# A change to a kernel

A Trainium2 kernel in raw Bass. Each change is traced through the code before it is run; then its result is given, and at the end why.

## The inputs

From the reference program:

~~~python
kernel_name = 'mk_prb_d2_jaxref_r8_1ff470'
~~~

The reference program's inputs, by name, type and shape:

~~~text
L0_attn_x: float32 [32, 256, 128]
L0_attn_Wq: float32 [128, 128]
L0_attn_bq: float32 [128]
L0_attn_Wk: float32 [128, 128]
L0_attn_bk: float32 [128]
L0_attn_Wv: float32 [128, 128]
L0_attn_bv: float32 [128]
L0_attn_Wo: float32 [128, 128]
L0_attn_bo: float32 [128]
L0_attn_g: float32 [16]
L0_attn_Wg1: float32 [64, 128]
L0_attn_bg1: float32 [64]
L0_attn_Wg2: float32 [16, 64]
L0_attn_bg2: float32 [16]
L0_ffn_Wr1: float32 [128, 32]
L0_ffn_br1: float32 [32]
L0_ffn_Wr2: float32 [32, 8]
L0_ffn_br2: float32 [8]
L0_ffn_Ws1: float32 [128, 512]
L0_ffn_bs1: float32 [512]
L0_ffn_Ws2: float32 [512, 128]
L0_ffn_bs2: float32 [128]
L0_ffn_We1: float32 [8, 128, 512]
L0_ffn_be1: float32 [8, 512]
L0_ffn_We2: float32 [8, 512, 128]
L0_ffn_be2: float32 [8, 128]
L1_attn_A_re: float32 [128, 64]
L1_attn_A_im: float32 [128, 64]
L1_attn_log_dt: float32 [128]
L1_attn_C_re: float32 [128, 64]
L1_attn_C_im: float32 [128, 64]
L1_attn_D: float32 [128]
L1_attn_W_out: float32 [128, 256]
L1_attn_b_out: float32 [256]
L1_attn_gamma: float32 [128]
L1_attn_beta: float32 [128]
L1_ffn_attn_nw: float32 [128]
L1_ffn_attn_nb: float32 [128]
L1_ffn_wg: float32 [128, 8]
L1_ffn_inter_w: float32 [8, 128, 512]
L1_ffn_inter_b: float32 [8, 512]
L1_ffn_output_w: float32 [8, 512, 128]
L1_ffn_output_b: float32 [8, 128]
L1_ffn_res_inter_w: float32 [128, 512]
L1_ffn_res_inter_b: float32 [512]
L1_ffn_res_output_w: float32 [512, 128]
L1_ffn_res_output_b: float32 [128]
L1_ffn_res_coef: float32 [128, 2]
~~~

## The kernel

This version passes the check below. Parts that the changes do not touch are left out, as marked.

~~~python
from contextlib import ExitStack, contextmanager
import numpy as np
import concourse.bass as bass
from concourse import mybir
F32 = mybir.dt.float32
F16 = mybir.dt.float16
ALU = mybir.AluOpType
ACT = mybir.ActivationFunctionType
AX = mybir.AxisListType
P = 128
B, T, D = 32, 256, 128
TOKENS = B * T
TILES = TOKENS // P
H, DK = 16, 8
HG = 64
E = 8
EA = E + 1
INTER = 512
KI = INTER // P
CAP = TOKENS // E
R1 = 32
NS = 64
GROUP = 4
GROUPS = TILES // GROUP
GN = GROUP * P
STACK = 4 * DK
VW = 32
PAIRS = H // 2
LOW = 16
CH = 16
KPAD = P + T
WCOLS = 32
LOT = 256
LOTS = (2 * TOKENS // LOT + E, TOKENS // LOT)
UNROLL = 4
PACK = INTER + KI * D + KI
ROW_ID, ROW_DW, ROW_W2, ROW_E1 = D, D + 1, D + 2, D + 3
ROW = D + 4
TINY = 1e-24
NEWTON = 3
ROOT_STEPS = 4 + 3 * NEWTON
EPS = 1e-5
EPS_NW = 1e-12
C_ID, C_TRI, C_JREV, C_LAG, C_MASK = 0, 128, 256, 264, 296
C_COUNT = C_MASK + 128
C_TOKEN = C_COUNT + 72
C_TABLE1 = C_TOKEN + 64
C_END = C_TABLE1 + 32
R_BQKV, R_BOUT, R_GAMMA, R_BETA = 0, 384, 640, 768
R_END = 896
class Chain:
    def __init__(self, engine, sem, first=0):
        self.engine, self.sem, self.first, self.n = engine, sem, first, 0
    def did(self, instruction):
        instruction.then_inc(self.sem, 1)
        self.n += 1
    def settle(self):
        self.engine.wait_ge(self.sem, self.first + self.n)
    def link(self, instruction):
        self.did(instruction)
        self.settle()
@contextmanager
def stage(nc, prefix, names):
    sems = {n: nc.alloc_semaphore(prefix + n) for n in names}
    with nc.Block() as block:
        yield sems, block
    nc.clear_and_free_semaphores(list(sems.values()))
    nc.all_engine_barrier()
def wait_from(engine, sem, value):
# ... lines 70 to 88 stand in the diff
            return ctx.enter_context(nc.sbuf_tensor(name, shape, dt))
        ps = ctx.enter_context(nc.psum_tensor("ps", [P, 8, 512], F32))
        stream = sb("stream", [P, TILES, D])
        xT = sb("xT", [P, TOKENS])
        cst = sb("cst", [P, C_END])
        rows = sb("rows", [P, R_END])
        ident16 = sb("ident16", [P, P], F16)
        weights = sb("weights", [P, TILES, WCOLS])
        power = sb("power", [P, 4 * H])
        post = sb("post", [P, 1])
        rowbuf = sb("rowbuf", [P, TILES, ROW])
        slots = sb("slots", [P, 2, TILES], mybir.dt.int32)
        table = sb("table", [P, LOTS[0]])
        table_int = sb("table_int", [P, LOTS[0]], mybir.dt.int32)
        slot_dram = [nc.dram_tensor(f"slots{i}", [(LOTS[i] * LOT + i * TOKENS), ROW], F32).ap() for i in range(2)]
        y_dram = [nc.dram_tensor(f"y{i}", [3 * TOKENS + LOTS[i] * LOT, D], F32).ap() for i in range(2)]
        kernel_dram = nc.dram_tensor("conv_kernel", [P, KPAD], F32).ap()
        ident = cst[:, C_ID:C_ID + P]
        m = dict(ps=ps, stream=stream, xT=xT, cst=cst, rows=rows, ident=ident, ident16=ident16,
                 weights=weights, power=power, post=post, kernel_dram=kernel_dram, rowbuf=rowbuf, slots=slots, table=table, table_int=table_int,
                 slot_dram=slot_dram, y_dram=y_dram, xn=rowbuf[:, :, 0:D])
        load_all(nc, a, m)
        conv_kernel(nc, a, m)
        with ExitStack() as layer:
            m["hsum"] = layer.enter_context(nc.sbuf_tensor("hsum", [HG, B], F32))
            m["gate"] = layer.enter_context(nc.sbuf_tensor("gate", [P, B], F32))
            norm_and_router(nc, a, m)
            top2(nc, a, m)
            attention(nc, a, m)
        grouped(nc, a, m, 0)
        shared(nc, a, m, 0)
        convolve(nc, a, m)
        glu_and_norm(nc, a, m)
        norm_and_gate1(nc, a, m)
        top1(nc, a, m)
        scatter1(nc, m)
        grouped(nc, a, m, 1)
        shared(nc, a, m, 1, out.rearrange("(t p) d -> p t d", p=P))
def load_all(nc, a, m):
    with nc.semaphore("loaded") as loaded, nc.Block() as block:
        @block.sync
        def _(sp):
            sp.dma_start(m["cst"][:, :], a["cst"]).then_inc(loaded, 16)
            sp.dma_start(m["rows"][:, :], a["rows"]).then_inc(loaded, 16)
            sp.dma_start(m["stream"][:, :, :], a["x"].rearrange("(t p) d -> p t d", p=P)).then_inc(loaded, 16)
            sp.wait_ge(loaded, 48)
        @block.vector
# ... lines 136 to 139 left out
def conv_kernel(nc, a, m):
    ps, cst, ident = m["ps"], m["cst"], m["ident"]
# ... lines 142 to 147 left out
    with ExitStack() as ctx:
# ... lines 149 to 161 left out
        sem, block = ctx.enter_context(stage(nc, "k_",
            ("loaded", "dt", "args", "expo", "sine", "pair", "turned", "copied", "product", "taps",
# ... lines 164 to 167 left out
        lag = cst[:, C_LAG:C_LAG + L2].unsqueeze(2).broadcast_to([P, L2, NS])
# ... lines 169 to 179 left out
        def _(act):
            act.wait_ge(sem["loaded"], 16)
# ... lines 182 to 187 left out
            for q in range(L2 // 4):
                act.wait_ge(sem["turned"], q + 1)
                k = 4 * q % LOW
                act.copy(pairT[:, 4 * q // LOW, :, k:k + 4].rearrange("p h l -> p l h"),
                         ps[:, q % 2, :].rearrange("p (l h) -> p l h", l=4)).then_inc(sem["copied"], 1)
        @block.vector
        def _(dve):
# ... lines 195 to 205 left out
            tt(decay[:, :, :], dre.unsqueeze(1).broadcast_to([P, L2, NS]), lag, ALU.mult).then_inc(sem["args"], 1)
            c.link(tt(phase[:, :, :], dim.unsqueeze(1).broadcast_to([P, L2, NS]), lag, ALU.mult))
# ... lines 208 to 264 left out
        def _(pe):
            pe.wait_ge(sem["pair"], 1)
            for q in range(L2 // 4):
# ... lines 268 to 272 left out
                ins.then_inc(sem["turned"], 1)
# ... lines 274 to 281 left out
def norm_and_router(nc, a, m):
    ps, stream, xT, ident = m["ps"], m["stream"], m["xT"], m["ident"]
    with ExitStack() as ctx:
# ... lines 285 to 288 left out
        bias = sb("b_router", [HG, 2])
# ... lines 290 to 296 left out
        sem, block = ctx.enter_context(stage(nc, "n_",
            ("loaded", "ones", "cleaned", "zeroed", "cleared", "numbered", "blanked0", "blanked1", "kept", "xn_ready", "turned", "xT_ready", "hidden_ready", "relu_ready", "gelu_done",
                "logits_ready", "logits_copied", "stats", "moments", "raised", "rstd")))
        chunks = [(i, k) for i in range(2) for k in range(LOTS[i] * LOT // (16 * P))]
        @block.sync
        def _(sp):
            sp.dma_start(w[:, :], a["w_router"]).then_inc(sem["loaded"], 16)
            sp.dma_start(wr2[:, :], a["wr2"]).then_inc(sem["loaded"], 16)
            sp.dma_start(bias[:, :], a["b_router"]).then_inc(sem["loaded"], 16)
            sp.wait_ge(sem["zeroed"], 1)
            for k in range(TOKENS // (16 * P)):
                sp.dma_start(m["y_dram"][1][16 * P * k:16 * P * (k + 1), :].rearrange("(p j) d -> p j d", p=P),
                             blank[:, 0, :, 0:D]).then_inc(sem["cleared"], 16)
            for n, (i, k) in enumerate(chunks):
                sp.wait_ge(sem["numbered"], n + 1)
                sp.dma_start(m["slot_dram"][i][16 * P * k:16 * P * (k + 1), :].rearrange("(p j) d -> p j d", p=P),
                             blank[:, n % 2, :, :]).then_inc(sem[f"blanked{n % 2}"], 16)
            sp.wait_ge(sem["cleared"], 16 * (TOKENS // (16 * P)))
            for u in range(2):
                sp.wait_ge(sem[f"blanked{u}"], 16 * len(chunks[u::2]))
        @block.gpsimd
        def _(pool):
            pool.wait_ge(sem["zeroed"], 1)
            for n, (i, k) in enumerate(chunks):
                if n >= 2:
                    pool.wait_ge(sem[f"blanked{n % 2}"], 16 * (n // 2))
                pool.iota(blank[:, n % 2, :, ROW_ID], pattern=[[1, 16]], base=2 * TOKENS + 16 * P * k,
                          channel_multiplier=16, allow_small_or_imprecise_dtypes=True).then_inc(sem["numbered"], 1)
            def root(g, u):
                inverse_root(pool, sem, g, rstd[:, u], m["power"])
            def keep(g, u):
                pool.wait_ge(sem["xn_ready"], g + 1)
                pool.tensor_copy(m["xn"][:, bass.ds(g * GROUP, GROUP), :], xn[:, u, :, :])\
                    .then_inc(sem["kept"], 1)
            staggered(pool, [(root, 0), (keep, 1)])
        @block.vector
        def _(dve):
            dve.memset(hidden[R1:R1 + 1, :, :], 1.0).then_inc(sem["ones"], 1)
            dve.memset(blank[:, :, :, :], 0.0).then_inc(sem["cleaned"], 1)
            dve.wait_ge(sem["cleaned"], 1)
            dve.memset(blank[:, :, :, ROW_E1:ROW], -1.0).then_inc(sem["zeroed"], 1)
            def measure(g, u):
                moments(dve, sem, g, stream, g * GROUP, stats[:, u], mv[:, u], rstd[:, u], m["post"], EPS)
            def normalise(g, u):
                dve.wait_ge(sem["rstd"], g + 1)
                wait_from(dve, sem["turned"], g - 1)
                wait_from(dve, sem["kept"], g - 1)
                for k in range(GROUP):
                    ins = dve.tensor_scalar(xn[:, u, k, :], tile_of(stream, g * GROUP + k),
                                            mv[:, u, k, 0:1], rstd[:, u, k:k + 1], ALU.subtract, ALU.mult)
                ins.then_inc(sem["xn_ready"], 1)
            def take_logits(g, u):
                dve.wait_ge(sem["logits_ready"], g + 1)
# ... lines 350 to 356 stand in the diff
            pe.wait_ge(sem["ones"], 1)
            def turn(g, u):
                pe.wait_ge(sem["xn_ready"], g + 1)
                wait_from(pe, sem["xT_ready"], g - 1)
                for k in range(GROUP):
                    ins = pe.transpose(ps[:, u, P * k:P * k + P], xn[:, u, k, :], ident)
                ins.then_inc(sem["turned"], 1)
            def make_hidden(g, u):
                pe.wait_ge(sem["xT_ready"], g + 1)
                wait_from(pe, sem["gelu_done"], g - 1)
                xg = xT[:, bass.ds(g * GN, GN)]
                pe.matmul(ps[0:R1, 2 + u, :], w[:, 0:R1], xg, start=True, stop=True)
                pe.matmul(ps[0:HG, 4 + u, :], w[:, R1:R1 + HG], xg, start=True, stop=True)\
                  .then_inc(sem["hidden_ready"], 1)
            def make_logits(g, u):
                pe.wait_ge(sem["relu_ready"], g + 1)
                wait_from(pe, sem["logits_copied"], g - 1)
                for k in range(GROUP):
                    ins = pe.matmul(ps[:, 6 + u, E * k:E * k + E], hidden[:, u, P * k:P * k + P], wr2[:, :],
                                    start=True, stop=True)
                ins.then_inc(sem["logits_ready"], 1)
            staggered(pe, [(turn, 0), (make_hidden, 1), (make_logits, 2)])
        @block.scalar
        def _(act):
            act.wait_ge(sem["loaded"], 48)
            def take_xT(g, u):
                act.wait_ge(sem["turned"], g + 1)
                act.copy(xT[:, bass.ds(g * GN, GN)], ps[:, u, :]).then_inc(sem["xT_ready"], 1)
            def activate(g, u):
                act.wait_ge(sem["hidden_ready"], g + 1)
                wait_from(act, sem["logits_ready"], g - 1)
                act.activation(hidden[0:R1, u, :], ps[0:R1, 2 + u, :], ACT.Relu, bias=bias[0:R1, 0:1])\
                   .then_inc(sem["relu_ready"], 1)
                for j in range(2):
                    ins = act.activation(junk[:, 2 * u + j, :], ps[0:HG, 4 + u, T * j:T * j + T], ACT.Gelu,
                                         bias=bias[:, 1:2],
                                         accum_out=m["hsum"][:, bass.ds(g * 2 + j, 1)])
                ins.then_inc(sem["gelu_done"], 1)
            staggered(act, [(take_xT, 0), (activate, 1)])
def first_of(c, dve, mask, value, best, tmp, jrev):
    wide = lambda t: t.unsqueeze(2).broadcast_to([P, TILES, E])
    c.link(dve.tensor_reduce(best[:, :], value[:, :, :], AX.X, ALU.max))
    c.link(dve.tensor_tensor(mask[:, :, :], value[:, :, :], wide(best[:, :]), ALU.is_equal))
    c.link(dve.tensor_tensor(mask[:, :, :], mask[:, :, :], jrev, ALU.mult))
    c.link(dve.tensor_reduce(tmp[:, :], mask[:, :, :], AX.X, ALU.max))
    c.link(dve.tensor_tensor(mask[:, :, :], jrev, wide(tmp[:, :]), ALU.is_equal))
# ... lines 403 to 410 left out
def top2(nc, a, m):
    ps, cst, weights = m["ps"], m["cst"], m["weights"]
    with ExitStack() as ctx:
# ... lines 414 to 423 left out
        before = sb("before2", [P, E, TILES])
        lots = sb("lots", [P, 4, E])
        reached = sb("reached", [P, LOTS[0], E])
        sem, block = ctx.enter_context(stage(nc, "t_",
            ("loaded", "args", "expo", "gate", "gated", "mask", "counts", "chain")))
# ... lines 429 to 435 left out
        def _(pe):
            pe.wait_ge(sem["loaded"], 32)
            pe.matmul(ps[:, 0, 0:B], wg2[:, :], m["hsum"][:, :], start=True, stop=True).then_inc(sem["gate"], 1)
            count(pe, m, sem, chosen, ones)
        @block.scalar
        def _(act):
            act.wait_ge(sem["loaded"], 32)
            act.wait_ge(sem["gate"], 1)
            act.activation(m["gate"][:, :], ps[:, 0, 0:B], ACT.Sigmoid, bias=gb[:, 0:1], scale=1.0 / T)
# ... lines 445 to 448 left out
            act.activation(v[2][:, :], v[2][:, :], ACT.Exp, scale=0.5).then_inc(sem["expo"], 1)
        @block.vector
        def _(dve):
# ... lines 452 to 472 left out
            places(c, dve, ps, ones, before, place, lots[:, 0, :])
            size, end, start, tmp = (lots[:, k, :] for k in range(4))
            c.link(ts(tmp, size, 1.0 / LOT, 0.5 - 0.5 / LOT, ALU.mult, ALU.add))
# ... lines 476 to 479 left out
            c.link(dve.scalar_tensor_tensor(place[:, :, :], start.unsqueeze(1).broadcast_to([P, TILES, E]),
                                            float(LOT), place[:, :, :], ALU.mult, ALU.add))
# ... lines 482 to 496 left out
def attention(nc, a, m):
    ps, stream, xT, ident, ident16 = m["ps"], m["stream"], m["xT"], m["ident"], m["ident16"]
    with ExitStack() as ctx:
# ... lines 500 to 503 left out
        xs = sb("xs", [P, T])
# ... lines 505 to 515 left out
        sem, block = ctx.enter_context(stage(nc, "a_",
            ("loaded", "v_zero", "v_ready", "xs_ready", "projected", "qkv_ready", "squared", "summed", "norms", "highs", "normal", "turned",
# ... lines 518 to 520 left out
        def take_stack(copy, which, par):
            copy(stackT[which][:, par, :, :], xb[:, which, :].bitcast(F16).rearrange("p (g t) -> p g t", t=T))\
                .then_inc(sem["stackT_ready"], 1)
        def over_batches(engine, body):
            body(0, 0)
            with engine.Fori(0, B // 2 - 1) as i:
# ... lines 527 to 535 left out
        def _(pe):
            def project(b):
                pe.wait_ge(sem["xs_ready"], b + 1)
                for t in range(2):
                    ins = pe.matmul(xb[:, t, 0:3 * D], xs[:, P * t:P * t + P], wqkv[:, :], start=True, stop=True)
                ins.then_inc(sem["projected"], 1)
            def turn_stacks(b):
# ... lines 543 to 551 left out
                ins.then_inc(sem["turned"], 1)
            def score(b, par, p):
# ... lines 554 to 556 left out
                for kt in range(2):
                    for j in range(2):
                        g, r = divmod(2 * p + j, 4)
                        rows = slice(32 * r, 32 * r + 32)
                        ins = pe.matmul(ps[:, 2 * (p % 2) + j, kt * T:kt * T + T],
                                        stackT[1][rows, par, g, kt * P:kt * P + P],
                                        stackT[0][rows, par, g, :], start=True, stop=True,
# ... lines 564 to 616 left out
            pe.wait_ge(sem["loaded"], 32)
# ... lines 618 to 626 left out
        def _(act):
            def slice_x(b):
                wait_from(act, sem["projected"], b)
                act.copy(xs[:, :], xT[:, bass.ds(b * T, T)]).then_inc(sem["xs_ready"], 1)
            def take_k(b, par):
                act.wait_ge(sem["turned"], b + 1)
                take_stack(act.copy, 1, par)
            def body(b, par):
                for p in range(PAIRS):
# ... lines 636 to 641 left out
                    act.activation(probs[:, p % 2, :, :, :].rearrange("p j k t -> p j (k t)"),
                                   ps[:, 2 * (p % 2):2 * (p % 2) + 2, :], ACT.Exp,
                                   scale=DK ** -0.5).then_inc(sem["probs"], 1)
# ... lines 645 to 657 left out
        def _(dve):
            def take_qkv(b, par):
                dve.wait_ge(sem["projected"], b + 1)
                wait_from(dve, sem["pv"], (b - 1) * PAIRS)
                rows = m["rows"]
                wide = rows[:, R_BQKV:R_BQKV + 2 * D].unsqueeze(1).broadcast_to([P, 2, 2 * D])
                dve.tensor_tensor(qk[:, :, :], xb[:, :, 0:2 * D], wide, ALU.add)
                for t in range(2):
                    ins = dve.tensor_tensor(
                        vext[:, par, t, :, 0:DK],
                        xb[:, t, 2 * D:3 * D].rearrange("p (h d) -> p h d", d=DK),
                        rows[:, R_BQKV + 2 * D:R_BQKV + 3 * D].rearrange("p (h d) -> p h d", d=DK), ALU.add)
# ... lines 670 to 684 left out
            def split(b):
                dve.wait_ge(sem["normal"], b + 1)
                wait_from(dve, sem["turned"], b)
# ... lines 688 to 703 left out
            def take_stacks(b, par):
                dve.wait_ge(sem["turned"], b + 1)
# ... lines 706 to 711 left out
            def normalise(b):
# ... lines 713 to 720 left out
            def gate(b):
                dve.wait_ge(sem["on_turned"], b + 1)
                dve.tensor_scalar(onT[:, :], xb[:, 0, 0:T], m["gate"][:, bass.ds(b, 1)], None, ALU.mult)\
                   .then_inc(sem["onT_ready"], 1)
            def add(b):
                dve.wait_ge(sem["mixed"], b + 1)
                s = stream[:, bass.ds(2 * b, 2), :]
                dve.tensor_tensor(s, s, xb[:, 1, 0:T].rearrange("p (t d) -> p t d", d=D), ALU.add)\
                   .then_inc(sem["added"], 1)
            def body(b, par):
# ... lines 731 to 734 left out
                if not first:
                    normalise(b - 1)
# ... lines 737 to 760 left out
            normalise(B - 1)
            gate(B - 1)
            add(B - 1)
def count(pe, m, sem, chosen, ones):
# ... lines 765 to 767 left out
    pe.matmul(m["ps"][:, 2, :], ones[:, :], flat, start=True, stop=True).then_inc(sem["counts"], 1)
# ... lines 769 to 771 left out
        ins = dve.tensor_tensor_scan(before[:, e, :], ones[:, 0:TILES], totals[:, e, :], 0.0, ALU.mult, ALU.add)
    c.link(ins)
    c.link(dve.tensor_copy(total, before[:, :, TILES - 1]))
    c.link(dve.tensor_tensor(before[:, :, :], before[:, :, :], totals, ALU.subtract))
    c.link(dve.tensor_tensor(place[:, :, :], ps[:, 1, :].rearrange("p (t e) -> p t e", e=E),
                             before[:, :, :].rearrange("p e t -> p t e"), ALU.add))
def scatter_tile(pool, m, layer, tile, choice):
    where = m["slots"][:, choice, tile:tile + 1]
    return pool.indirect_dma_start(m["slot_dram"][layer], bass.IndirectOffsetOnAxis(ap=where, axis=0),
                                   m["rowbuf"][:, tile, :], None)
def scatter1(nc, m):
    with nc.semaphore("scattered1") as scattered, nc.Block() as block:
        @block.gpsimd
        def _(pool):
            for t in range(TILES):
                scatter_tile(pool, m, 1, t, 0).then_inc(scattered, 16)
            pool.wait_ge(scattered, 16 * TILES)
def grouped(nc, a, m, layer):
    ps, ident = m["ps"], m["ident"]
    lots = LOTS[layer]
    act_func = (ACT.Silu, ACT.Gelu_apprx_tanh)[layer]
    HALVES = LOT // P
    with ExitStack() as ctx:
        def sb(name, shape, dt=F32):
            return ctx.enter_context(nc.sbuf_tensor(f"{name}_{layer}", shape, dt))
        packs = sb("packs", [P, E, PACK])
        own = sb("own", [P, UNROLL, PACK])
        nwb = sb("nwb_g", [P, 2])
        rows = sb("slot_rows", [P, UNROLL, HALVES, ROW])
        xs = sb("slot_x", [P, 2, LOT])
        hidden = sb("slot_h", [P, 2, KI, LOT])
        first = sb("first", [P, UNROLL, HALVES])
        weight = sb("weight", [P, UNROLL, HALVES])
        where = sb("where", [P, UNROLL, HALVES], mybir.dt.int32)
        y = sb("slot_y", [P, UNROLL, HALVES, D])
        sem, block = ctx.enter_context(stage(nc, f"r{layer}_",
            ["loaded", "own_ready", "turned", "x_ready", "upped", "hidden_ready", "downed",
                "first_ready", "picked", "weight_ready", "y_ready", "y_seen", "y_free"]
               + [f"rows{j}" for j in range(UNROLL)] + [f"sent{j}" for j in range(UNROLL)]))
        slots = m["slot_dram"][layer][0:lots * LOT, :].rearrange("(t p j) d -> p t (j d)", p=P, j=HALVES)
        @block.sync
        def _(sp):
            sp.dma_start(packs[:, :, :], a[f"experts{layer}"][:, 0:E, :]).then_inc(sem["loaded"], 16)
            sp.dma_start(nwb[:, :], a["nwb"]).then_inc(sem["loaded"], 16)
            with sp.Fori(0, lots // UNROLL) as i:
                for j in range(UNROLL):
                    sp.wait_ge(sem["downed"], i * UNROLL + j + 1)
# ... lines 819 to 834 stand in the diff
                dve.wait_ge(sem["first_ready"], t + 1)
                dve.scalar_tensor_tensor(where[:, j, :], first[:, j, :], -float(TOKENS), rows[:, j, :, ROW_ID],
                                         ALU.mult, ALU.add)
                dve.tensor_tensor(weight[:, j, :], first[:, j, :], rows[:, j, :, ROW_DW], ALU.mult)\
                    .then_inc(sem["picked"], 1)
# ... lines 840 to 891 stand in the diff
                for k in range(KI):
                    ins = pe.matmul(ps[:, 2 * (j % 2) + k // 2, (k % 2) * LOT:(k % 2) * LOT + LOT],
# ... lines 894 to 901 stand in the diff
                    for k in range(KI):
                        n = INTER + D * k
# ... lines 904 to 949 stand in the diff
    choices = 2 - layer
    with ExitStack() as ctx:
        def sb(name, shape, dt=F32):
            return ctx.enter_context(nc.sbuf_tensor(f"{name}_{layer}", shape, dt))
        pack = sb("pack", [P, PACK])
        out_bias = sb("out_bias", [P, GN])
        hidden = sb("h", [P, 2, KI, GN])
        ws = sb("ws", [P, 2, P])
        wsT = sb("wsT", [P, 2, P])
        routed = sb("routed", [P, 2, choices, GROUP, D])
        stats, mv, rstd = sb("stats_n", [P, 2, GROUP, 6]), sb("mv_n", [P, 2, GROUP, 2]), sb("rstd_n", [P, 2, GROUP])
        sem, block = ctx.enter_context(stage(nc, f"e{layer}_",
            ("loaded", "upped", "hidden_ready", "downed", "ws_ready", "ws_turned", "wsT_ready", "summed",
                "added", "chain", "routed0", "routed1", "stats", "moments", "raised", "rstd", "added_seen", "stored")))
        y = m["y_dram"][layer][0:choices * TOKENS, :].rearrange("(c t p) d -> c p t d", c=choices, p=P)
        @block.sync
        def _(sp):
            sp.dma_start(pack[:, :], a[f"experts{layer}"][:, E, :]).then_inc(sem["loaded"], 16)
            sp.dma_start(out_bias[:, :], a[f"out_bias{layer}"]).then_inc(sem["loaded"], 16)
            def load_routed(g, u):
                sp.wait_ge(sem["summed"], g + 1)
                for c in range(choices):
                    sp.dma_start(routed[:, u, c, :, :], y[c][:, bass.ds(g * GROUP, GROUP), :])\
                      .then_inc(sem[f"routed{u}"], 16)
            def store(g, u):
                sp.wait_ge(sem["added"], g + 2)
                sp.dma_start(out[:, bass.ds(g * GROUP, GROUP), :], stream[:, bass.ds(g * GROUP, GROUP), :])\
                  .then_inc(sem["stored"], 16)
            if layer == 0:
                staggered(sp, [(load_routed, 0)])
            else:
                staggered(sp, [(load_routed, 0), (store, 2)])
                sp.wait_ge(sem["stored"], 16 * GROUPS)
        @block.gpsimd
        def _(pool):
            def gather_weights(g, u):
                pool.wait_ge(sem["ws_turned"], g + 1)
                pool.tensor_copy(ws[:, u, :], weights[:, bass.ds(g * GROUP, GROUP), :].rearrange(
                    "p k e -> p (k e)")).then_inc(sem["ws_ready"], 1)
            def root(g, u):
                inverse_root(pool, sem, g, rstd[:, u], m["power"])
            staggered(pool, [(gather_weights, 0)] if layer else [(gather_weights, 0), (root, 1)])
        @block.tensor
        def _(pe):
            pe.wait_ge(sem["loaded"], 32)
            pe.sem_inc(sem["ws_turned"], 2)
            pe.sem_inc(sem["downed"], 2)
            def make_hidden(g, half):
                for k in range(KI):
                    pe.wait_ge(sem["hidden_ready"], g * KI + k + 1)
                    pe.matmul(ps[:, k, :], pack[:, P * k:P * k + P], xT[:, bass.ds(g * GN, GN)],
                              start=True, stop=True).then_inc(sem["upped"], 1)
# ... lines 1002 to 1005 left out
            def make_out(g, half):
                pe.wait_ge(sem["hidden_ready"], g * KI + 2 * KI)
                pe.wait_ge(sem["summed"], g + 1)
                for t in range(GROUP):
                    for k in range(KI):
                        n = INTER + D * k
                        pe.matmul(ps[:, 4 + half, P * t:P * t + P], hidden[:, half, k, P * t:P * t + P],
                                  pack[:, n:n + D], start=(k == 0), stop=(k == KI - 1))
                pe.wait_ge(sem["wsT_ready"], g + 2)
                pe.wait_ge(sem["added"], g + 1)
                pe.matmul(ps[:, 6, :], wsT[:, half, :], out_bias[:, :], start=True, stop=True)\
                  .then_inc(sem["downed"], 1)
            with pe.Fori(0, GROUPS // 2) as i:
                make_hidden(i * 2, 0)
                turn_weights(i * 2, 0)
                make_hidden(i * 2 + 1, 1)
                make_out(i * 2, 0)
                turn_weights(i * 2 + 1, 1)
                make_out(i * 2 + 1, 1)
        @block.scalar
        def _(act):
            act.wait_ge(sem["loaded"], 32)
            act.sem_inc(sem["hidden_ready"], KI)
            with act.Fori(0, GROUPS // 2) as i:
                for half in range(2):
                    g = i * 2 + half
                    act.wait_ge(sem["downed"], g + 1)
                    for k in range(KI):
                        act.wait_ge(sem["upped"], g * KI + k + 1)
                        act.activation(hidden[:, half, k, :], ps[:, k, :], act_func,
                                       bias=pack[:, PACK - KI + k:PACK - KI + k + 1])\
                           .then_inc(sem["hidden_ready"], 1)
        @block.vector
        def _(dve):
            dve.sem_inc(sem["summed"], 2)
            dve.sem_inc(sem["added"], 1)
            dve.sem_inc(sem["wsT_ready"], 1)
            def add_all(g, u):
                tiles = stream[:, bass.ds(g * GROUP, GROUP), :]
# ... lines 1045 to 1053 left out
                for k in range(GROUP):
                    tile = tile_of(stream, g * GROUP + k)
                    ins = dve.scalar_tensor_tensor(
                        tile, ps[:, 4 + u, P * k:P * k + P],
                        weights[:, bass.ds(g * GROUP + k, 1), E:E + 1].rearrange("p k e -> p (k e)"),
# ... lines 1059 to 1063 left out
            def measure(g, u):
                dve.wait_ge(sem["added"], g + 2)
                dve.sem_inc(sem["added_seen"], 1)
                moments(dve, sem, g, stream, g * GROUP, stats[:, u], mv[:, u], rstd[:, u], m["post"], EPS)
            def normalise(g, u):
# ... lines 1069 to 1072 left out
            staggered(dve, [(add_all, 0)] if layer else [(normalise, 2), (measure, 1), (add_all, 0)])
def tile_of(t, k):
    return t[:, bass.ds(k, 1), :].rearrange("p k d -> p (k d)")
def moments(dve, sem, g, source, first, stats, mv, rstd, post, eps):
    for k in range(GROUP):
        ins = dve.bn_stats(stats[:, k, :], tile_of(source, first + k))
# ... lines 1079 to 1082 left out
        ins = dve.bn_aggr(mv[:, k, :], stats[:, k, :])
# ... lines 1084 to 1086 left out
def inverse_roots(c, x, guess, root):
    dve, bits = c.engine, mybir.dt.int32
# ... lines 1089 to 1093 left out
    for _ in range(NEWTON):
# ... lines 1095 to 1100 left out
def convolve(nc, a, m):
    ps, xn, ident = m["ps"], m["xn"], m["ident"]
    y = m["xT"][:, :].rearrange("p (t h) -> p t h", h=D)
    QUADS = CH // 4
    with ExitStack() as ctx:
# ... lines 1106 to 1108 left out
        sem, block = ctx.enter_context(stage(nc, "c_",
            ("loaded0", "loaded1", "xc_ready", "convolved", "yb_ready", "turned", "placed")))
        @block.sync
        def _(sp):
            for q in range(D // CH):
                sp.wait_ge(sem["convolved"], q + 1)
                src = bass.AP(m["kernel_dram"].tensor, q * (CH * KPAD), [[1, P], [KPAD, CH], [1, T]])
                sp.dma_start(toeplitz[:, q % 2, :, :], src).then_inc(sem[f"loaded{q % 2}"], 16)
        @block.gpsimd
        def _(pool):
            with pool.Fori(0, D // CH // 2) as i:
                for u in range(2):
                    q = i * 2 + u
                    pool.wait_ge(sem["convolved"], q + 1)
                    for t in range(2):
                        ins = pool.tensor_copy(
                            xc[:, u, :, t, :],
                            xn[:, t::2, bass.ds(q * CH, CH)].rearrange("p b c -> p c b"))
                    ins.then_inc(sem["xc_ready"], 1)
        @block.tensor
        def _(pe):
            pe.sem_inc(sem["convolved"], 2)
            pe.sem_inc(sem["turned"], 1)
            with pe.Fori(0, D // CH // 2) as i:
                for u in range(2):
# ... lines 1134 to 1153 left out
                    ins.then_inc(sem["turned"], 1)
        @block.scalar
        def _(act):
            act.sem_inc(sem["yb_ready"], 1)
            with act.Fori(0, D // CH // 2) as i:
                for u in range(2):
                    q = i * 2 + u
                    act.wait_ge(sem["convolved"], q + 3)
                    act.wait_ge(sem["turned"], q + 1)
                    act.copy(yb[:, :, :], ps[:, 2 * u:2 * u + 2, :].rearrange(
                        "p k (j t) -> p (k j) t", t=T)[:, :, ::-1]).then_inc(sem["yb_ready"], 1)
        @block.vector
        def _(dve):
            dve.sem_inc(sem["placed"], 1)
            with dve.Fori(0, D // CH) as q:
                dve.wait_ge(sem["turned"], q + 2)
                for t in range(2):
                    ins = dve.tensor_copy(y[:, t::2, bass.ds(q * CH, CH)].rearrange("p b c -> p c b"),
                                          ps[:, 4 + t, :].rearrange("p (c b) -> p c b", b=B))
                ins.then_inc(sem["placed"], 1)
def glu_and_norm(nc, a, m):
    ps, stream, ident, rows = m["ps"], m["stream"], m["ident"], m["rows"]
    y = m["xT"][:, :].rearrange("p (t h) -> p t h", h=D)
    with ExitStack() as ctx:
# ... lines 1178 to 1185 left out
        sem, block = ctx.enter_context(stage(nc, "g_",
            ("loaded", "staged", "turned", "yT_ready", "projected", "biased", "tanh", "gated", "stats", "moments", "raised", "rstd",
                "shifted", "scaled")))
        wide = lambda first, n: rows[:, first:first + n].unsqueeze(1).broadcast_to([P, GROUP, n])
# ... lines 1190 to 1193 left out
        def _(pool):
            def shift(g, u):
                tiles = stream[:, bass.ds(g * GROUP, GROUP), :]
# ... lines 1197 to 1199 left out
            staggered(pool, [(shift, 0), (root, 1)])
        @block.tensor
        def _(pe):
            pe.wait_ge(sem["loaded"], 16)
            def turn(g, u):
                pe.wait_ge(sem["staged"], g + 1)
                wait_from(pe, sem["yT_ready"], g - 1)
                for k in range(GROUP):
                    ins = pe.transpose(ps[:, u, P * k:P * k + P], ys[:, u, k, :], ident)
                ins.then_inc(sem["turned"], 1)
# ... lines 1210 to 1216 left out
            staggered(pe, [(turn, 0), (project, 1)])
        @block.scalar
        def _(act):
            def fix(g, u):
                wait_from(act, sem["turned"], g - 1)
                act.copy(ys[:, u, :, :], y[:, bass.ds(g * GROUP, GROUP), :]).then_inc(sem["staged"], 1)
            def take_yT(g, u):
                act.wait_ge(sem["turned"], g + 1)
                wait_from(act, sem["projected"], g - 1)
                act.activation(yT[:, u, :], ps[:, u, :], ACT.Gelu_apprx_tanh).then_inc(sem["yT_ready"], 1)
            def gate(g, u):
                act.wait_ge(sem["biased"], g + 1)
                act.activation(glu[:, u, :, D:2 * D], glu[:, u, :, D:2 * D], ACT.Tanh, scale=0.5)\
                   .then_inc(sem["tanh"], 1)
            staggered(act, [(fix, 0), (take_yT, 1), (gate, 2)])
        @block.vector
        def _(dve):
# ... lines 1234 to 1246 left out
            def normalise(g, u):
                dve.wait_ge(sem["rstd"], g + 1)
                for k in range(GROUP):
                    ins = dve.scalar_tensor_tensor(z[:, u, k, :], glu[:, u, k, 0:D], mv[:, u, k, 0:1],
                                                   rows[:, R_GAMMA:R_GAMMA + D], ALU.subtract, ALU.mult)
# ... lines 1252 to 1258 left out
            staggered(dve, [(normalise, 2), (gate_and_measure, 1), (add_bias, 0), (add, 2)])
def norm_and_gate1(nc, a, m):
    ps, stream, xn, xT, ident = m["ps"], m["stream"], m["xn"], m["xT"], m["ident"]
    with ExitStack() as ctx:
# ... lines 1263 to 1265 left out
        nwb = sb("nwb", [P, 2])
# ... lines 1267 to 1269 left out
        sem, block = ctx.enter_context(stage(nc, "q_",
            ("loaded", "stats", "moments", "raised", "rstd", "normal", "turned", "aT_ready", "kept", "kept_seen", "logits", "taken")))
        @block.sync
        def _(sp):
            sp.dma_start(wg[:, :], a["wg"]).then_inc(sem["loaded"], 16)
            sp.dma_start(nwb[:, :], a["nwb"]).then_inc(sem["loaded"], 16)
        @block.gpsimd
        def _(pool):
            def root(g, u):
                inverse_root(pool, sem, g, rstd[:, u], m["power"])
            def add_residual(g, u):
                tiles = stream[:, bass.ds(g * GROUP, GROUP), :]
                pool.tensor_tensor(tiles, tiles, xn[:, bass.ds(g * GROUP, GROUP), :], ALU.add)\
                    .then_inc(sem["kept"], 1)
            staggered(pool, [(root, 0), (add_residual, 0)])
        @block.vector
        def _(dve):
            def measure(g, u):
                moments(dve, sem, g, xn, g * GROUP, stats[:, u], mv[:, u], rstd[:, u], m["post"], EPS_NW)
            def normalise(g, u):
                dve.wait_ge(sem["rstd"], g + 1)
                wait_from(dve, sem["turned"], g - 1)
# ... lines 1292 to 1295 left out
            def keep(g, u):
                dve.wait_ge(sem["normal"], g + 1)
                dve.wait_ge(sem["kept"], g + 1)
                dve.sem_inc(sem["kept_seen"], 1)
                dve.tensor_copy(xn[:, bass.ds(g * GROUP, GROUP), :], z[:, u, :, :])
            def take_logits(g, u):
                dve.wait_ge(sem["logits"], g + 1)
                dve.tensor_copy(m["weights"][:, bass.ds(g * GROUP, GROUP), 0:E + 2],
                                ps[:, 2 + u, 0:GROUP * (E + 2)].rearrange("p (k e) -> p k e", e=E + 2))\
                   .then_inc(sem["taken"], 1)
            staggered(dve, [(normalise, 1), (measure, 0), (keep, 1), (take_logits, 3)])
        @block.tensor
        def _(pe):
            pe.wait_ge(sem["loaded"], 32)
            def turn(g, u):
                pe.wait_ge(sem["normal"], g + 1)
                wait_from(pe, sem["aT_ready"], g - 1)
                for k in range(GROUP):
                    ins = pe.transpose(ps[:, u, P * k:P * k + P], z[:, u, k, :], ident)
                ins.then_inc(sem["turned"], 1)
# ... lines 1316 to 1322 left out
            staggered(pe, [(turn, 0), (make_logits, 1)])
        @block.scalar
        def _(act):
            act.wait_ge(sem["loaded"], 32)
            def take_aT(g, u):
                act.wait_ge(sem["turned"], g + 1)
                wait_from(act, sem["logits"], g - 1)
                act.activation(xT[:, bass.ds(g * GN, GN)], ps[:, u, :], ACT.Identity, bias=nwb[:, 1:2],
                               scale=nwb[:, 0:1])
                act.activation(aT[:, u, :], ps[:, u, :], ACT.Identity, bias=nwb[:, 1:2],
                               scale=nwb[:, 0:1]).then_inc(sem["aT_ready"], 1)
            staggered(act, [(take_aT, 0)])
def top1(nc, a, m):
    ps, cst, weights = m["ps"], m["cst"], m["weights"]
    with ExitStack() as ctx:
# ... lines 1338 to 1340 left out
        place, before = sb("place", [P, TILES, E]), sb("before", [P, E, TILES])
# ... lines 1342 to 1347 left out
        sem, block = ctx.enter_context(stage(nc, "o_",
            ("args", "expo", "mask", "counts", "chain")))
# ... lines 1350 to 1358 left out
        def _(pe):
            count(pe, m, sem, mask, ones)
# ... lines 1361 to 1393 left out
def constants():
# ... lines 1395 to 1402 left out
    c[:, C_TABLE1:C_TABLE1 + LOTS[1]] = np.arange(LOTS[1]) * LOT // CAP
    c[:, C_MASK:C_MASK + P] = np.kron(np.eye(8), np.ones((LOW, LOW)))
    return c
def arrange(i):
# ... lines 1407 to 1410 left out
    def pack(up, shared_up, down, shared_down, bias, shared_bias):
        up = np.concatenate([up, shared_up[None]]).transpose(1, 0, 2)
        down = np.concatenate([down, shared_down[None]]).reshape(EA, KI, P, D).transpose(2, 0, 1, 3)
        bias = np.concatenate([bias, shared_bias[None]]).reshape(EA, KI, P).transpose(2, 0, 1)
        return np.concatenate([up, down.reshape(P, EA, KI * D), bias], axis=2)
    def out_bias(rows):
        o = np.zeros((GROUP, WCOLS, GROUP, D), np.float32)
        for k in range(GROUP):
            o[k, 0:len(rows), k] = rows
        return o.reshape(P, GN)
    r = {
        "x": f("L0_attn_x").reshape(TOKENS, D),
        "cst": constants(),
        "rows": np.broadcast_to(np.concatenate([
            f("L0_attn_bq"), f("L0_attn_bk"), f("L0_attn_bv"), f("L1_attn_b_out"), f("L1_attn_gamma"),
            f("L1_attn_beta")]), (P, R_END)),
        "s4": np.concatenate([f("L1_attn_A_re"), f("L1_attn_A_im"), f("L1_attn_C_re"), f("L1_attn_C_im"),
                              column(f("L1_attn_log_dt")), column(f("L1_attn_D"))], axis=1),
        "w_router": np.concatenate([f("L0_ffn_Wr1"), f("L0_attn_Wg1").T], axis=1),
        "wr2": np.concatenate([f("L0_ffn_Wr2"), f("L0_ffn_br2")[None]]),
        "b_router": np.stack([np.pad(f("L0_ffn_br1"), (0, HG - R1)), f("L0_attn_bg1")], axis=1),
        "wg2": np.repeat(f("L0_attn_Wg2").T, DK, axis=1),
        "gate_bias": np.repeat(np.stack([f("L0_attn_bg2"), f("L0_attn_g")], axis=1), DK, axis=0),
        "wqkv": np.concatenate([f("L0_attn_Wq").T, f("L0_attn_Wk").T, f("L0_attn_Wv").T], axis=1),
# ... lines 1435 to 1438 left out
        "wg": np.concatenate([f("L1_ffn_wg"), f("L1_ffn_res_coef")], axis=1),
        "nwb": np.stack([f("L1_ffn_attn_nw"), f("L1_ffn_attn_nb")], axis=1),
# ... lines 1441 to 1455 left out
~~~

## The check

Each version is built for the chip and then run in the instruction-level simulator with its race detector on. The run must end, and the outputs must be finite and agree with the reference within bounds. A version can fail by a data race, a semaphore race, a deadlock, NaN or inf, wrong values, a read of memory that it has not written, or a refusal by the build. The simulator fills memory that was never written with NaN and refuses most reads of bytes that still belong to an earlier tile.

## Change 1, to the kernel above

~~~diff
--- before.py
+++ after.py
@@ -70,19 +70,20 @@
     if isinstance(value, int) and value <= 0:
         return
     engine.wait_ge(sem, value)
-def staggered(engine, steps, peeled=4):
+def staggered(engine, steps, count=GROUPS, buffers=2):
+    peeled = 4
     for i in range(peeled):
         for step, lag in steps:
             if i >= lag:
-                step(i - lag, (i - lag) % 2)
-    with engine.Fori(0, (GROUPS - peeled) // 2) as r:
-        for u in range(2):
+                step(i - lag, (i - lag) % buffers)
+    with engine.Fori(0, (count - peeled) // buffers) as r:
+        for u in range(buffers):
             for step, lag in steps:
-                step(r * 2 + (u + peeled - lag), (u - lag) % 2)
-    for i in range(GROUPS, GROUPS + max(lag for _, lag in steps)):
+                step(r * buffers + (u + peeled - lag), (u - lag) % buffers)
+    for i in range(count, count + max(lag for _, lag in steps)):
         for step, lag in steps:
-            if i - lag < GROUPS:
-                step(i - lag, (i - lag) % 2)
+            if i - lag < count:
+                step(i - lag, (i - lag) % buffers)
 def build(nc, a, out):
     with ExitStack() as ctx:
         def sb(name, shape, dt=F32):
@@ -350,7 +351,7 @@
                 dve.tensor_copy(m["weights"][:, bass.ds(g * GROUP, GROUP), 0:E],
                                 ps[:, 6 + u, 0:GROUP * E].rearrange("p (k e) -> p k e", e=E))\
                    .then_inc(sem["logits_copied"], 1)
-            staggered(dve, [(measure, 0), (normalise, 1), (take_logits, 3)])
+            staggered(dve, [(measure, 0), (normalise, 1), (take_logits, 4)])
         @block.tensor
         def _(pe):
             pe.wait_ge(sem["loaded"], 48)
@@ -819,16 +820,16 @@
                     sp.wait_ge(sem["weight_ready"], i * UNROLL + j + 1)
                     sp.dma_start(rows[:, j, :, :].rearrange("p h d -> p (h d)"), slots[:, bass.ds(i * UNROLL + j, 1), :].rearrange(
                         "p t d -> p (t d)")).then_inc(sem[f"rows{j}"], 16)
+        def rows_loaded(t, j):
+            return t * (16 // UNROLL) + (16 - 16 // UNROLL * j)
         @block.vector
         def _(dve):
-            dve.wait_ge(sem["loaded"], 32)
-            def get_own(i, j):
-                t = i * UNROLL + j
+            def get_own(t, j):
                 dve.wait_ge(sem["downed"], t + 1)
                 e = dve.value_load(m["table_int"][0:1, bass.ds(t, 1)], min_val=0, max_val=E - 1)
                 dve.tensor_copy(own[:, j, :], packs[:, bass.ds(e, 1), :].rearrange("p e n -> p (e n)"))\
                     .then_inc(sem["own_ready"], 1)
-                dve.wait_ge(sem[f"rows{j}"], i * 16 + 16)
+                dve.wait_ge(sem[f"rows{j}"], rows_loaded(t, j))
                 dve.wait_ge(sem["y_free"], t + 1)
                 dve.tensor_scalar(first[:, j, :], rows[:, j, :, ROW_E1], m["table"][:, bass.ds(t, 1)], None,
                                   ALU.is_equal).then_inc(sem["first_ready"], 1)
@@ -840,52 +841,53 @@
                 dve.wait_ge(sem["picked"], t + 1)
                 dve.tensor_tensor(weight[:, j, :], weight[:, j, :], rows[:, j, :, ROW_W2], ALU.add)\
                     .then_inc(sem["weight_ready"], 1)
-            def put_y(i, j):
-                t = i * UNROLL + j
+            def take_x(t, j):
+                dve.wait_ge(sem["turned"], t + 1)
+                dve.wait_ge(sem["upped"], (t + 1) * 2)
+                x, xT = xs[:, j % 2, :], ps[:, 4 + j % 2, 0:LOT]
+                if layer:
+                    ins = dve.tensor_scalar(x, xT, nwb[:, 0:1], nwb[:, 1:2], ALU.mult, ALU.add)
+                else:
+                    ins = dve.tensor_copy(x, xT)
+                ins.then_inc(sem["x_ready"], 1)
+            def put_y(t, j):
                 dve.wait_ge(sem["weight_ready"], t + UNROLL + 1)
                 dve.wait_ge(sem["downed"], t + UNROLL + 1)
                 for h in range(HALVES):
                     ins = dve.tensor_scalar(y[:, j, h, :], ps[:, 6 + j % 2, P * h:P * h + P],
                                             weight[:, j, h:h + 1], None, ALU.mult)
                 ins.then_inc(sem["y_ready"], 1)
+            dve.sem_inc(sem["x_ready"], 2)
             dve.sem_inc(sem["y_ready"], 2)
             dve.sem_inc(sem["weight_ready"], UNROLL)
-            with dve.Fori(0, lots // UNROLL) as i:
-                get_own(i, 0)
-                get_own(i, 1)
-                for j in range(UNROLL):
-                    if j + 2 < UNROLL:
-                        get_own(i, j + 2)
-                    put_y(i, j)
+            dve.wait_ge(sem["loaded"], 32)
+            staggered(dve, [(get_own, 0), (take_x, 0), (put_y, 2)], lots, UNROLL)
         @block.gpsimd
         def _(pool):
             pool.sem_inc(sem["y_free"], UNROLL)
-            with pool.Fori(0, lots // UNROLL) as i:
-                def sent(j):
-                    pool.wait_ge(sem[f"sent{j}"], (i + 1) * (16 * HALVES))
-                    pool.sem_inc(sem["y_free"], 1)
-                for j in range(UNROLL):
-                    pool.wait_ge(sem["y_ready"], i * UNROLL + j + 3)
-                    pool.sem_inc(sem["y_seen"], 1)
-                    for h in range(HALVES):
-                        pool.indirect_dma_start(
-                            m["y_dram"][layer], bass.IndirectOffsetOnAxis(ap=where[:, j, h:h + 1], axis=0),
-                            y[:, j, h, :], None).then_inc(sem[f"sent{j}"], 16)
-                    if j >= 2:
-                        sent(j - 2)
-                for j in range(UNROLL - 2, UNROLL):
-                    sent(j)
+            def send(t, j):
+                pool.wait_ge(sem["y_ready"], t + 3)
+                pool.sem_inc(sem["y_seen"], 1)
+                for h in range(HALVES):
+                    pool.indirect_dma_start(
+                        m["y_dram"][layer], bass.IndirectOffsetOnAxis(ap=where[:, j, h:h + 1], axis=0),
+                        y[:, j, h, :], None).then_inc(sem[f"sent{j}"], 16)
+            def free(t, j):
+                pool.wait_ge(sem[f"sent{j}"], t * (16 * HALVES // UNROLL)
+                             + 16 * HALVES // UNROLL * (UNROLL - j))
+                pool.sem_inc(sem["y_free"], 1)
+            staggered(pool, [(send, 0), (free, 2)], lots, UNROLL)
         @block.tensor
         def _(pe):
             pe.sem_inc(sem["downed"], UNROLL)
-            def turn(i, j):
-                pe.wait_ge(sem[f"rows{j}"], i * 16 + 16)
-                pe.wait_ge(sem["x_ready"], i * UNROLL + j + 1)
+            pe.sem_inc(sem["upped"], 4)
+            def turn(t, j):
+                pe.wait_ge(sem[f"rows{j}"], rows_loaded(t, j))
+                pe.wait_ge(sem["x_ready"], t + 1)
                 for h in range(HALVES):
                     ins = pe.transpose(ps[:, 4 + j % 2, P * h:P * h + P], rows[:, j, h, 0:D], ident)
                 ins.then_inc(sem["turned"], 1)
-            def make_hidden(i, j):
-                t = i * UNROLL + j
+            def make_hidden(t, j):
                 pe.wait_ge(sem["x_ready"], t + 3)
                 pe.wait_ge(sem["own_ready"], t + 1)
                 pe.wait_ge(sem["hidden_ready"], t + 1)
@@ -894,8 +896,7 @@
                                     own[:, j, P * k:P * k + P], xs[:, j % 2, :], start=True, stop=True)
                     if k % 2 == 1:
                         ins.then_inc(sem["upped"], 1)
-            def make_out(i, j):
-                t = i * UNROLL + j
+            def make_out(t, j):
                 pe.wait_ge(sem["hidden_ready"], t + 3)
                 pe.wait_ge(sem["y_ready"], t + 1)
                 for h in range(HALVES):
@@ -904,46 +905,21 @@
                         ins = pe.matmul(ps[:, 6 + j % 2, P * h:P * h + P], hidden[:, j % 2, k, P * h:P * h + P],
                                         own[:, j, n:n + D], start=(k == 0), stop=(k == KI - 1))
                 ins.then_inc(sem["downed"], 1)
-            with pe.Fori(0, lots // UNROLL) as i:
-                turn(i, 0)
-                turn(i, 1)
-                make_hidden(i, 0)
-                for j in range(UNROLL):
-                    if j + 1 < UNROLL:
-                        make_hidden(i, j + 1)
-                    if j + 2 < UNROLL:
-                        turn(i, j + 2)
-                    make_out(i, j)
+            staggered(pe, [(turn, 0), (make_hidden, 1), (make_out, 2)], lots, UNROLL)
         @block.scalar
         def _(act):
+            act.sem_inc(sem["hidden_ready"], 2)
             act.wait_ge(sem["loaded"], 32)
-            act.sem_inc(sem["x_ready"], 2)
-            act.sem_inc(sem["hidden_ready"], 2)
-            def take_x(i, j):
-                act.wait_ge(sem["turned"], i * UNROLL + j + 1)
-                if layer:
-                    ins = act.activation(xs[:, j % 2, :], ps[:, 4 + j % 2, 0:LOT], ACT.Identity,
-                                         bias=nwb[:, 1:2], scale=nwb[:, 0:1])
-                else:
-                    ins = act.copy(xs[:, j % 2, :], ps[:, 4 + j % 2, 0:LOT])
-                ins.then_inc(sem["x_ready"], 1)
-            def activate(i, j):
-                t = i * UNROLL + j
+            def activate(t, j):
                 act.wait_ge(sem["downed"], t + UNROLL - 1)
                 for k in range(KI):
                     if k % 2 == 0:
-                        act.wait_ge(sem["upped"], t * 2 + k // 2 + 1)
+                        act.wait_ge(sem["upped"], t * 2 + (k // 2 + 5))
                     ins = act.activation(hidden[:, j % 2, k, :],
                                          ps[:, 2 * (j % 2) + k // 2, (k % 2) * LOT:(k % 2) * LOT + LOT],
                                          act_func, bias=own[:, j, PACK - KI + k:PACK - KI + k + 1])
                 ins.then_inc(sem["hidden_ready"], 1)
-            with act.Fori(0, lots // UNROLL) as i:
-                take_x(i, 0)
-                take_x(i, 1)
-                for j in range(UNROLL):
-                    activate(i, j)
-                    if j + 2 < UNROLL:
-                        take_x(i, j + 2)
+            staggered(act, [(activate, 0)], lots, UNROLL)
 def shared(nc, a, m, layer, out=None):
     ps, stream, xT, weights, ident = m["ps"], m["stream"], m["xT"], m["weights"], m["ident"]
     act_func = (ACT.Silu, ACT.Gelu_apprx_tanh)[layer]
~~~

### Trace

1. Hunks in the diff's order.
- `staggered`: signature becomes `count=GROUPS, buffers=2`, peeled fixed at 4.
- Router: `take_logits` lag 3 to 4; touches banks 6 and 7, `logits_copied`.
- `grouped`, DVE: `rows_loaded(t, j)`, `get_own(t, j)`, new `take_x` moved from ACT (xs, banks 4/5, nwb, `x_ready`), `put_y(t, j)`, schedule `[(get_own, 0), (take_x, 0), (put_y, 2)]`.
- Pool: `send` lag 0, `free` lag 2; `y_ready`, `sent{j}`, `y_free`.
- PE: `upped` pre-raised by 4; `turn` 0, `make_hidden` 1, `make_out` 2.
- ACT: only `activate`, with its `upped` threshold shifted.

2. Loop coverage. LOTS = (2·8192/256+8, 32) = (72, 32). With buffers 4: peeled 0..3, then 68/4 = 17 or 28/4 = 7 trips, ending at 71 or 31. In the Fori, `r * buffers + (u + peeled - lag)` with lag 2 and r=0, u=0 gives t=2, and j = (0-2)%4 = 2, which agrees with t%4. The tail `range(count, count + 2)` runs the last two lagged steps. With buffers 2 and 16 groups: 4 + 6·2 = 16. Printed callers pass no third positional argument except the new ones. The index arithmetic holds.

3. Router lag 4. Peeled i=0..3 never meets lag 4; the Fori starts at g=0 and covers 0..11; the tail covers 12..15. Could PE starve? At PE slot p, `make_logits(p-2)` needs `logits_copied` >= p-3, so `take_logits(p-4)`, which is DVE slot p. In that same PE slot `turn(p)` already needs `normalise(p)`, DVE slot p+1, so slot p is passed anyway. `take_logits(p-4)` needs `make_logits(p-4)`, PE slot p-2. The overwrite of bank 6+u is still held by `wait_from(pe, sem["logits_copied"], g - 1)`. No cycle here and no unordered bank access.

4. Thresholds in `grouped`. `rows_loaded`: t=4i+j gives 4t+16-4j = 16i+16, the old value. `free`: t·8 + 8(4-j) = 32i+32, equal to `(i + 1) * (16 * HALVES)`. `upped`: starts at 4; half k//2 of `make_hidden(t)` brings it to 2t+5+k//2, exactly ACT's wait. All three counts agree.

5. Is `take_x` on DVE protected? It waits `turned` >= t+1 (turn(t) complete) and `upped` >= 2t+2, which is 4+2(t-1), so `make_hidden(t-2)` has finished with xs[j%2]. PE's `turn(t)` waits `x_ready` >= t+1; with 2 pre-raised, that is `take_x(t-2)` complete, so bank 4+j%2 is free. Operands: one PSUM input, an SBUF output, and for layer 1 scalars `nwb[:, 0:1]` and `nwb[:, 1:2]`, loaded before by `dve.wait_ge(sem["loaded"], 32)`. The Trainium skill's PSUM page allows VectorE one tensor input from PSUM, and pointer scalars do not count. The arithmetic x·w+b matches the removed Identity activation. This move closes.

6. Remaining PE and ACT protection. `make_hidden(t)` waits `hidden_ready` >= t+1, so activate(t-2) has left banks 2(j%2) and the next. `make_out(t)` waits `y_ready` >= t+1, so put_y(t-2) has left bank 6+j%2. `activate(t)` waits `downed` >= t+3, so make_out(t-2) has left hidden[j%2]. `own[j]` is overwritten after `downed` >= t+1, make_out(t-4), which itself waited for activate(t-4). Data ordering is sound.

7. Now the progress of DVE against Pool. DVE's order by slot:
- slot 0: get_own(0), take_x(0)
- slot 1: get_own(1), take_x(1)
- slot 2: get_own(2), take_x(2), put_y(0)
- slot 3: get_own(3), take_x(3), put_y(1)
- slot 4 (Fori r=0, u=0): get_own(4), take_x(4), put_y(2).

Pool's order: send(0); send(1); send(2), free(0); send(3), free(1); and so on.

Does DVE reach put_y(2)? get_own(4) contains `dve.wait_ge(sem["y_free"], t + 1)`, which is `y_free` >= 5. The start value is 4 from `pool.sem_inc(sem["y_free"], UNROLL)`. The only other increment is in `free`, so free(0) is required.

8. What does free(0) need? Pool issues it after send(2), whose first line is `pool.wait_ge(sem["y_ready"], t + 3)`, i.e. 5. `y_ready` begins at 2 from `dve.sem_inc(sem["y_ready"], 2)`; put_y(0) makes 3 and put_y(1) makes 4. The fifth comes from put_y(2), which DVE issues only after get_own(4). So DVE waits in get_own(4) for free(0), and Pool waits in send(2) for put_y(2). Each engine processes its own stream in order, so neither wait is passed.

9. Was this cycle present in the removed schedule? The removed DVE loop ran put_y(0), put_y(1), put_y(2), put_y(3) inside trip 0, before get_own of trip 1, so `y_ready` reached 6 before `y_free` >= 5 was asked for. The new stagger puts get_own(4) ahead of put_y(2). The removed Pool loop freed slot 0 after sending 2, the same lag, which was harmless only with that drain at the trip's end. The new combination is what closes the cycle.

10. Can the first slots run far enough for this to be reached, or does something stop earlier? get_own(0..3) need `downed` >= 1..4 (pre-raised 4), `y_free` >= 1..4 (pre-raised 4) and rows loaded, which need `weight_ready` <= 4 (pre-raised 4). take_x(0) needs turn(0) with `x_ready` >= 1, met by 2. take_x(2) needs `upped` >= 6, make_hidden(0), PE slot 1, which needs only take_x(0), own(0) and turn(1). put_y(0) needs make_out(0), PE slot 2, after turn(2) and make_hidden(1); all available. Slot 3 goes likewise. Then DVE stops at get_own(4), with the later engines behind it: PE's slot 4 turn(4) can run, since it needs only `x_ready` >= 5 and rows, but make_hidden(4) never gets `own_ready` and `x_ready`. SP stalls behind them.

11. Any data race before that point? In the four slots no buffer of four is reused, and the two-deep xs, hidden and banks are guarded as in steps 5 and 6. The pre-raises are each issued by the same engine that makes the later increments, so no wait is met by differing increments. SBUF allocations are unchanged, and no new operand looks illegal.

12. Weighing: one finding, a circular wait between DVE's `y_free` >= 5 and Pool's `y_ready` >= 5 in layer 0 of `grouped`, certain on every schedule because it is fixed by the two program orders. Nothing found comes earlier. The forecast is a hang at the first Fori slot of the grouped expert stage.

Verdict before the run: it deadlocks (chance of passing: 3 in 100).

### Result

The version deadlocked.

~~~text
DeadlockException: Deadlock detected!
simulate(): machine quiescent with 7 timeline(s) still parked — deadlock:
  Core 0: DVE waits for PL, PL waits for DVE.
  The program has branches, so an instruction said to be still to come may never run.
  Core 0: DVE is stuck at I-2830 (RegisterAlu, just before kernel.py:834): r0_y_free (Sem113) is 4 and must be >= 5. PL I-3019 (EventSemaphore, just before kernel.py:872) would add 1, but comes 5 instructions after I-3011, where PL is stuck; 7 more instructions would add to it.
  Core 0: PL is stuck at I-3011 (EventSemaphore, just before kernel.py:872): r0_y_ready (Sem111) is 4 and must be >= 5. DVE I-2846 (TensorScalarPtr, kernel.py:857) would add 1, but comes 10 instructions after I-2830, where DVE is stuck; 5 more instructions would add to it.
  Core 0: PE is stuck at I-3228 (EventSemaphore, just before kernel.py:895): r0_x_ready (Sem104) is 6 and must be >= 7. DVE I-2840 (TensorCopy, kernel.py:851) would add 1, but comes 6 instructions after I-2830, where DVE is stuck; 3 more instructions would add to it.
  Core 0: SP is stuck at I-2658 (EventSemaphore, just before kernel.py:821): r0_downed (Sem107) is 7 and must be >= 8. PE I-3215 (Matmult, kernel.py:905) adds 1 on each pass of its loop, and PE is stuck in that loop at I-3228; 5 more instructions would add to it.
  Core 0: ACT is stuck at I-3375 (Activation, kernel.py:918): r0_upped (Sem105) is 12 and must be >= 13. PE I-3201 (Matmult, kernel.py:895) adds 1 on each pass of its loop, and PE is stuck in that loop at I-3228; 9 more instructions would add to it.
~~~

## Why change 1 failed

Another version passed the same check. Against the failing version:

~~~diff
--- before.py
+++ after.py
@@ -876,7 +876,7 @@
                 pool.wait_ge(sem[f"sent{j}"], t * (16 * HALVES // UNROLL)
                              + 16 * HALVES // UNROLL * (UNROLL - j))
                 pool.sem_inc(sem["y_free"], 1)
-            staggered(pool, [(send, 0), (free, 2)], lots, UNROLL)
+            staggered(pool, [(free, 2), (send, 0)], lots, UNROLL)
         @block.tensor
         def _(pe):
             pe.sem_inc(sem["downed"], UNROLL)
~~~

The two program orders close a circle in layer 0. DVE's list `[(get_own, 0), (take_x, 0), (put_y, 2)]` puts get_own(4) before put_y(2). get_own(4) asks `dve.wait_ge(sem["y_free"], t + 1)`, that is 5. Pool pre-raises `y_free` to 4, and only `free` adds more.

Pool's list `[(send, 0), (free, 2)]` puts send(2) before free(0). send(2) asks `pool.wait_ge(sem["y_ready"], t + 3)`, again 5. `y_ready` stands at 2 plus put_y(0) and put_y(1), so 4. The fifth increment is put_y(2), behind get_own(4). The message prints both pairs: 4 where 5 is needed. The stalls of PE, ACT and SP follow from these.

The removed loops issued all four `put_y` calls of a trip before the next trip's `get_own(i, 0)`, so the same late free was harmless there.

The repair `[(free, 2), (send, 0)]` puts free(0) before send(2). Its own wait needs only the sends of tile 0, which put_y(0) allows, and send(1), which Pool issues before it, needs put_y(1); DVE issues both before get_own(4). In general free(t-4) comes after send(t-3), which needs put_y(t-3), and DVE issues that before get_own(t). This cures the order.

A chip would hang too (not run): each engine follows its own instruction stream, and the debugging page lists unsatisfiable semaphore waits as a cause of hangs.

The trace in hindsight. The forecast was right, with the right cause. Steps 7 and 8 decided it, and the message prints their values.

Step 10 is false in "make_hidden(4) never gets `own_ready`": get_own(4) issues its copy with `then_inc(sem["own_ready"], 1)` before the `y_free` wait, so `own_ready` can reach 5. Only `x_ready`, 6 against 7, is missing, as the message says.

Step 11 is false in "no buffer of four is reused": `downed` is 7 and SP waits for 8, the wait of tile 7. The loads of tiles 4 to 6 into `rows` slots 0 to 2 were therefore already issued, and get_own(4) rewrites `own` slot 0 before its stop. These are guarded by `downed` and `weight_ready`. The result leaves steps 3 and 5 without a fault, and the passing version keeps both changes.

To carry over. When per-trip loops become one continuous stagger, write out the order of each pair of engines that wait on each other, and check that a slot's release comes before any wait whose increment stands behind that slot's reuse.
